# A change to a kernel

A Trainium2 kernel in raw Bass. Each change is traced through the code before it is run; then its result is given, and at the end why.

## The inputs

The reference program's inputs, by name, type and shape:

~~~text
x: float32 [2, 256, 256]
ctx_1024: float32 [2, 4096, 256]
mask_1x1xSxS2_bk1: bool [1, 1, 256, 4096]
L0_xattn_w_q: float32 [256, 256]
L0_xattn_b_q: float32 [256]
L0_xattn_w_k: float32 [256, 256]
L0_xattn_b_k: float32 [256]
L0_xattn_w_v: float32 [256, 256]
L0_xattn_b_v: float32 [256]
L0_xattn_w_o: float32 [256, 256]
L0_xattn_b_o: float32 [256]
L0_attn_Wq: float32 [256, 256]
L0_attn_Wk: float32 [256, 256]
L0_attn_Wv: float32 [512, 256]
L0_attn_Wg: float32 [512, 256]
L0_attn_Wo: float32 [256, 512]
L0_attn_gnorm_w: float32 [128]
L0_ffn_gate_w: float32 [256, 8]
L0_ffn_gate_b: float32 [8]
L0_ffn_expert_w: float32 [8, 256, 256]
L0_ffn_expert_b: float32 [8, 256]
~~~

## The kernel

This version passes the check below. Parts that the changes do not touch are left out, as marked.

~~~python
from contextlib import ExitStack, contextmanager
import numpy as np
import concourse.bass as bass
from concourse import mybir
F32 = mybir.dt.float32
BF16 = mybir.dt.bfloat16
I32 = mybir.dt.int32
U8 = mybir.dt.uint8
U16 = mybir.dt.uint16
ALU = mybir.AluOpType
ACT = mybir.ActivationFunctionType
AXX = mybir.AxisListType.X
AXXY = mybir.AxisListType.XY
P = 128
NB = 2
NQ = 256
D = 256
NKEY = 4096
NBLK = NKEY // P
NH, DK = 16, 16
QT = NQ // P
TT = NB * QT
KIN = D // P
KB = 7
CH = KB * P
HC = CH // 2
G = 4
NG = NH // G
STAGES = NB * NG
E1 = DK + 1
PADV = 32
# ... lines 32 to 38 left out
NPROD = len(K_PART)
MROW = NPROD * DK
COLS = 32
KROWS = MROW + 4
HF = P // DK
HIDDEN = -1e30
FLOOR_NEG = 1e20
ALL_HIDDEN = QT * (P // 2) * 257
RH, RDK, RDV = 4, 64, 128
NV = RH * RDV
NE = 8
# ... lines 50 to 53 left out
TILES = QT * G
NT = STAGES * TILES
NU = STAGES * KB
NVP = 4
PROBS = 6
# ... lines 59 to 62 left out
FIRST_TILES = 10
def tile_steps():
    out = []
    for m in range(NT):
        st, i = divmod(m, TILES)
# ... lines 68 to 71 left out
        else:
            out.append(KB * (st - 1) - 4 + KB * i // TILES)
    return out
TILE_STEP = tile_steps()
# ... lines 76 to 85 stand in the diff
A0, QB, S0, OB, XB = 0, 2, 4, 6, 7
XB_USES = [("rows", 0)]
for n_ in range(NU):
    XB_USES += [("out", OUT_AT[n_])] if n_ in OUT_AT else []
# ... lines 90 to 98 stand in the diff
       "combined": STAGES, "hide_ready": 1, "pad_taken": 1, "masks_loaded": 32, "ctx_loaded0": 16, "ctx_loaded1": 16,
       "mrows_loaded0": 8 * STAGES, "mrows_loaded1": 8 * STAGES,
       "k_stacked0": 96, "k_stacked1": 96, "k_stacked2": 96, "k_stacked3": 96,
       "dve_chain": DVE_CHAIN}
# ... lines 103 to 109 stand in the diff
SIDE_AT = {what: n for n, what in enumerate(SIDES)}
TB, SIDE = 0, 2
AT_BANKS = (0, 1, 5, 6)
TWO_BANKS = 6
# ... lines 114 to 119 stand in the diff
    def __init__(self, sems, it, loop):
        self.sems, self.it, self.loop = sems, it, loop
        self.ring = GENERAL_RING if loop else RING
# ... lines 123 to 125 left out
    def at(self, name, n):
        return self.sems[name], (self.it * PER[name] + n if self.loop else n)
    def key(self, name, n):
        if self.loop:
            return self.at(name, n + 1)
# ... lines 131 to 145 stand in the diff
    with ExitStack() as ctx:
# ... lines 147 to 151 left out
        identb = sb("identb", [P, P], BF16)
# ... lines 153 to 156 left out
        xnT = sb("xnT", [P, KIN, TT * P])
        wq = sb("wq", [P, KIN, D])
        wk = sb("wk", [P, KIN, D])
# ... lines 160 to 163 left out
        bk = sb("bk", [P, KIN])
# ... lines 165 to 175 left out
        blocks = sb("blocks", [P, NBLK])
# ... lines 177 to 193 left out
        x1 = mask_room[:, 0:TT * D].rearrange("p (t c) -> p t c", t=TT)
        x2 = mask_room[:, TT * D:2 * TT * D].rearrange("p (t c) -> p t c", t=TT)
        ctxT = sb("ctxT", [P, NB, KIN, CH])
# ... lines 197 to 201 left out
        k_full = sb("k_full", [P, 2, CH])
        kpart = sb("kpart", [P, KIN, 3, CH], BF16)
        kstack = sb("kstack", [P, NB, NH, CH], BF16)
        qstack = sb("qstack", [P, NH, NB, NQ], BF16)
        vals = sb("vals", [P, NB, KB, VROW])
        prob = sb("prob", [P, PROBS, 2 * NQ])
# ... lines 208 to 214 left out
        mpart = sb("mpart", [P, 2, QT, 4, G], BF16)
# ... lines 216 to 222 left out
        nwts = sb("nwts", [P, TT, NE])
# ... lines 224 to 226 left out
        wT = sb("wT", [NE, TT, P])
# ... lines 228 to 248 left out
        w_exp = [ctx_room[:, 0:NE * D].rearrange("p (e n) -> p e n", e=NE),
                 kpart_room[:, 0:2 * NE * D].bitcast(F32).rearrange("p (e n) -> p e n", e=NE)]
# ... lines 251 to 264 left out
        bank = ctx.enter_context(nc.psum_tensor("bank", [P, 8, 512], F32))
        xbank_b = bank[:, XB, :].bitcast(BF16)
# ... lines 267 to 276 left out
        only = Chunk({n: sem(n) for n in [*(n for n in PER if n not in LOOP_ONLY), *("first_k_" + n for n in ("hi", "taken", "mid", "cut"))]}, 0, False)
# ... lines 278 to 292 left out
        def _(sp):
# ... lines 294 to 326 left out
            def load_rows(c, st):
                b, g = divmod(st, NG)
                sp.wait_ge(*c.at("mrows_ready", st + 1))
                sp.dma_start(qstack[MROW:KROWS, G * g:G * g + G, b, :], mrows[:, st % 2, :]).then_inc(c[f"mrows_loaded{st % 2}"], 16)
            def late_weights():
                sp.dma_start(w_ret[:, :, :], a["w_ret"].rearrange("(c p) n -> p c n", p=P)).then_inc(s["late_loaded"], 16)
                sp.dma_start(w_reto[:, :, :], a["w_reto"].rearrange("(c p) n -> p c n", p=P)).then_inc(s["late_loaded"], 16)
# ... lines 334 to 363 left out
            with sp.If(fast > 0):
# ... lines 365 to 383 stand in the diff
                stack_second_batch()
# ... lines 385 to 455 left out
                pool.tensor_copy(kpart[:, f, 0, :], full).then_inc(c["k_hi"], 1)
# ... lines 457 to 459 left out
                pool.tensor_tensor(full, full, kpart[:, f, 0, :], ALU.subtract).then_inc(c["k_rest"], 1)
# ... lines 461 to 463 left out
                pool.tensor_copy(kpart[:, f, 1, :], full).then_inc(c["k_mid"], 1)
# ... lines 465 to 467 left out
                pool.tensor_tensor(kpart[:, f, 2, :], full, kpart[:, f, 1, :], ALU.subtract).then_inc(c["k_cut"], 1)
# ... lines 469 to 542 left out
        def _(pe):
# ... lines 544 to 558 left out
            def queries(n):
# ... lines 560 to 563 left out
                out = bank[:, S0 + 1, f * NQ:(f + 1) * NQ] if b else bank[:, QB + f, 0:NQ]
                for i in range(KIN):
                    mm = pe.matmul(out, wq[:, i, f * P:(f + 1) * P], xnT[:, i, b * NQ:(b + 1) * NQ], start=(i == 0), stop=(i == KIN - 1),
# ... lines 567 to 575 stand in the diff
                return c.at("max_read", n + 1)
            def take_pair(c, kind, n):
                at = c.ring_at[kind, n]
                if at >= 2:
                    if c.loop:
                        settle(pe)
                    pe.wait_ge(*release(c, *c.ring[at - 2]))
                return c.pair(kind, n)
            def keys_half(c, n, h):
                b, f = divmod(n, KIN)
                if c.loop:
                    settle(pe)
                if n == 0 and h == 0 and not c.loop:
                    pe.wait_ge(s["ctx_half"], 16)
# ... lines 590 to 606 stand in the diff
                        mm = pe.matmul(out[:, (k - blocks[0]) * D:(k - blocks[0] + 1) * D], ctxT[:, b, i, k * P:(k + 1) * P], wv[:, i, :],
                                       start=(i == 0), stop=(i == KIN - 1))
                mm.then_inc(c["v_ready"], 1)
            def values(c, n):
                if n == 0:
                    pe.wait_ge(s["wv_loaded"], 16)
                if n >= 2:
                    pe.wait_ge(*c.at("v_evac", n - 1))
# ... lines 615 to 621 stand in the diff
                qt, j = divmod(i, G)
# ... lines 623 to 651 left out
            def take_last_bank(c, kind, st):
                n = XB_AT[kind, st]
                if n:
                    if c.loop:
                        settle(pe)
                    kind, st = XB_USES[n - 1]
                    pe.wait_ge(*c.at("mrows_ready" if kind == "rows" else "combined", st + 1))
# ... lines 659 to 665 left out
            def first_rows():
                pe.wait_ge(*only.at("max_cut", 1))
                pe.wait_ge(*only.at("v_evac", NVP))
                pe.wait_ge(s["odd_counted"], 1)
                pe.wait_ge(s["ident_ready"], 16 + 1)
                for half_, where in enumerate((XB, OB)):
                    for hh in range(2):
                        for qt in range(QT):
                            mm = pe.matmul(bank[MROW:KROWS, where, hh * NQ + qt * P:hh * NQ + (qt + 1) * P],
# ... lines 675 to 686 stand in the diff
                pe.wait_ge(*c.at("outT_ready", st + 1))
                take_last_bank(c, "out", st)
                for qt in range(QT):
                    mm = pe.transpose(bank[:, XB, qt * P:(qt + 1) * P], outT[:, st % 2, qt * P:(qt + 1) * P], ident[:, :])
                mm.then_inc(c["out_turned"], 1)
            def scores(c, u, jj):
# ... lines 693 to 707 stand in the diff
                        for j4 in range(0, P, COLS):
                            mm = pe.matmul(out[j4:j4 + COLS, hh * NQ:(hh + 1) * NQ], kstack[0:KROWS, b, h, kt * P + j4:kt * P + j4 + COLS],
                                           qstack[0:KROWS, h, b, :], start=True, stop=True, tile_position=(0, j4), skip_group_check=True)
# ... lines 711 to 713 left out
                if c.loop:
                    mm = pe.matmul(out, identb[:, :], hide_k[:, kt, :].unsqueeze(1).to_broadcast([P, 2, NQ]),
                                   start=False, stop=True, skip_group_check=True)
                mm.then_inc(c["score_ready"], 1)
            def weighted(c, u):
                st, kt = divmod(u, KB)
                b, g = divmod(st, NG)
                if kt == 0 and st:
                    pe.wait_ge(*c.at("outT_ready", st))
                pe.wait_ge(*c.at("prob_ready", 2 * u + 2))
                for j in range(G):
                    e = (G * g + j) * E1
                    mm = pe.matmul(bank[32 * j:32 * j + PADV, OB, 0:NQ], vals[:, b, kt, e:e + PADV],
                                   prob[:, (2 * u + j // 2) % PROBS, (j % 2) * NQ:(j % 2 + 1) * NQ], start=(kt == 0), stop=(kt == KB - 1),
                                   tile_position=(0, 32 * j), skip_group_check=True)
                mm.then_inc(c["prob_used"], 1)
            def steps(c):
                for n in range(NU):
# ... lines 732 to 743 left out
                    for m in tiles:
# ... lines 745 to 766 stand in the diff
            turns, sides = [], []
            def turn(kind, t, out, src, blocks, width=P):
                assert TURNS[len(turns)] == (kind, t)
                before = len(turns) - 1 if len(turns) < TWO_BANKS else len(turns)
                if before > 0:
                    pe.wait_ge(s["turn_taken"], before)
                for f in range(blocks):
                    mm = pe.transpose(out[:, f * P:(f + 1) * P], src[:, f * width:(f + 1) * width], ident[:, :])
                mm.then_inc(s["turned"], 1)
                turns.append((kind, t))
            def taken(kind, t):
# ... lines 778 to 787 stand in the diff
                for c in range(KIN):
                    mm = pe.matmul(bank[:, AT_BANKS[t], 0:D], xnT[:, c, t * P:(t + 1) * P], wo[:, c, :], start=(c == 0), stop=(c == KIN - 1))
                mm.then_inc(s["o_ready"], 1)
# ... lines 791 to 793 left out
            def turn_xn(kind, t):
                pe.wait_ge(s[kind + "_ready"], t + 1)
                turn(kind, t, bank[:, turn_bank(kind, t), :], xn[:, t, :], KIN)
            def project_ret(t, m, halves=(0, 1)):
                taken("n2", t)
                if t:
                    pe.wait_ge(s[("rope_read", "v_taken", "gated_ready")[m]], t)
                for c in halves:
                    mm = pe.matmul(bank[:, 2 + m, :], xnT[:, c, t * P:(t + 1) * P], w_ret[:, c, m * 512:(m + 1) * 512],
                                   start=(c == 0), stop=(c == KIN - 1))
                if KIN - 1 in halves:
                    mm.then_inc(s["proj_ready"], 1)
            def turn_first_half():
                pe.wait_ge(s["late_loaded"], 16 * 10)
# ... lines 808 to 835 stand in the diff
                project_ret(0, 2, (1,))
                attention_out(2)
# ... lines 838 to 859 left out
                def ret_values(r):
# ... lines 861 to 869 left out
                    pe.matmul(late_, w[:, P:2 * P], v_tok[:, 2 * b, cols], start=True, stop=False)
# ... lines 871 to 883 stand in the diff
                    pe.wait_ge(s["rope_read"], TT)
                    out = side("ro", t)
                    for c in range(4):
                        mm = pe.matmul(out[:, 0:D], yT[:, c, t * P:(t + 1) * P], w_reto[:, c, :], start=(c == 0), stop=(c == 3))
                    mm.then_inc(s["side_ready"], 1)
                def turn_y(t):
                    pe.wait_ge(s["y_ready"], RH * (t + 1))
                    turn("y", t, bank[:, TB, :], y_tok[:, t, :], 4)
                def logits(t):
# ... lines 893 to 896 left out
                    mm.then_inc(s["side_ready"], 1)
                def pair(t, pr, halves=(0, 1)):
                    m = t * (NE // 2) + pr
                    if m >= len(PAIR_BANKS) and 0 in halves:
                        pe.wait_ge(s["pair_read"], 2 * (m - len(PAIR_BANKS) + 1))
                    for c in halves:
                        mm = pe.matmul(bank[:, PAIR_BANKS[m % 4], :], xnT[:, c, t * P:(t + 1) * P],
                                       w_exp[c][:, 2 * pr:2 * pr + 2, :], start=(c == 0), stop=(c == KIN - 1),
# ... lines 905 to 928 stand in the diff
                pair(0, 0)
# ... lines 930 to 949 left out
                pair(2, 0)
                logits(3)
# ... lines 952 to 964 stand in the diff
                shown = shown_late.rearrange("p t k -> p (t k)")
# ... lines 966 to 973 left out
            def odd_sums():
                pe.wait_ge(s["early_summed"], 2)
                pe.wait_ge(s["uneven"], 1)
# ... lines 977 to 984 stand in the diff
            values(only, 0)
# ... lines 986 to 1014 left out
            with pe.If(fast < 1):
# ... lines 1016 to 1023 left out
                with each_window(pe, count) as c:
                    for n in range(NB * KIN):
# ... lines 1026 to 1032 stand in the diff
                    turn_rows(c, 0)
                    steps(c)
# ... lines 1035 to 1037 left out
                turn_at(0)
                turn_at(1)
# ... lines 1040 to 1046 stand in the diff
            act.dma_start(ident[:, :], a["ident"]).then_inc(s["ident_ready"], 16)
            act.dma_start(bk[:, :], a["bk"]).then_inc(s["bias_loaded"], 16)
# ... lines 1049 to 1052 left out
            act.copy(identb[:, :], ident[:, :]).then_inc(s["ident_ready"], 1)
# ... lines 1054 to 1065 left out
            def turn_out(b):
                act.wait_ge(s["xnT_ready"], b + 1)
                act.copy(xnT[:, :, b * NQ:(b + 1) * NQ], bank[:, S0, :].rearrange("p (f q) -> p f q", f=KIN)).then_inc(s["xnT_evac"], 1)
# ... lines 1069 to 1075 left out
            def queries_out(n):
# ... lines 1077 to 1079 left out
                act.activation(q_rest[:, n, :], src, ACT.Identity, bias=bq4[:, f:f + 1]).then_inc(s["q_taken"], 1)
            def keys_half_out(c, n, h):
                f = n % KIN
                act.wait_ge(*c.at("k_ready", 2 * n + h + 1))
                if c.loop:
                    settle(act)
                if n >= 2 and h == 0:
# ... lines 1087 to 1105 stand in the diff
            def rows_out(c, st):
                act.wait_ge(*c.at("rows_turned", st + 1))
                if st >= 2:
                    if c.loop:
# ... lines 1110 to 1115 stand in the diff
                    settle(act)
                    act.wait_ge(*c.at("scaled", st - 3))
                act.activation(alpha[:, st % 4, :], mdiff[:, st % 2, :], ACT.Exp).then_inc(c["alpha_ready"], 1)
            def outputs_out(c, st):
                act.wait_ge(*c.at("prob_used", KB * (st + 1)))
                if st >= 2:
                    if c.loop:
                        settle(act)
                    act.wait_ge(*c.at("out_turned", st - 1))
                act.copy(outT[:, st % 2, :], bank[:, OB, 0:NQ]).then_inc(c["outT_ready"], 1)
            def exps(c, n):
                u, jj = divmod(n, 2)
# ... lines 1128 to 1131 left out
                    act.wait_ge(*c.at("prob_used", u - 2))
# ... lines 1133 to 1154 stand in the diff
                            old_weight(c, ROWS_AT[n])
                outputs_out(c, STAGES - 1)
            takes = TURNS[:2 * QT]
            def take_turn(kind, t, out, src, **how):
                assert TURNS[len(takes)] == (kind, t)
                act.wait_ge(s["turned"], len(takes) + 1)
                act.activation(out, src, ACT.Identity if "bias" in how else ACT.Copy, **how).then_inc(s["turn_taken"], 1)
                takes.append((kind, t))
# ... lines 1163 to 1168 left out
            def tail_of_all():
# ... lines 1170 to 1177 left out
                def take_qk(t):
                    take_turn("qk", t, qkT[:, :, t * P:(t + 1) * P], bank[:, TB, :].rearrange("p (f q) -> p f q", f=4))
                def squares_of(t):
                    act.wait_ge(s["ret_ready"], RH * (t // QT + 1))
                    if t >= 2:
                        act.wait_ge(s["sq_ready"], RH * (t - 1))
# ... lines 1184 to 1186 left out
                def take_y(t):
                    take_turn("y", t, yT[:, :, t * P:(t + 1) * P], bank[:, TB, :].rearrange("p (f q) -> p f q", f=4), scale=gn[:, 0:1])
                def gate_exp(t):
# ... lines 1190 to 1196 stand in the diff
                    if t:
                        take_qk(t - 1)
# ... lines 1199 to 1202 left out
                take_qk(TT - 2)
# ... lines 1204 to 1211 stand in the diff
                take_xn("n3", 0)
                take_xn("n3", 1)
# ... lines 1214 to 1221 left out
                take_xn("n3", 2)
                take_xn("n3", 3)
# ... lines 1224 to 1235 stand in the diff
            count_hidden()
            keys_out(only, 1)
# ... lines 1238 to 1263 left out
            with act.If(fast < 1):
                act.wait_ge(s["pad_spread"], 1)
                act.copy(pads[:, :], bank[:, OB, 0:NCH]).then_inc(s["pad_copied"], 1)
                act.wait_ge(s["more_ready"], 2)
                count = act.value_load(n_windows[0:1, 0:1], min_val=1, max_val=NCH)
                with each_window(act, count) as c:
# ... lines 1270 to 1276 stand in the diff
                    old_weight(c, 0)
# ... lines 1278 to 1281 left out
        def _(dve):
            count = {"dve_pre": 0, "dve_post": 0, "roots": 0}
            def then(which, ins, wait=True):
# ... lines 1285 to 1318 left out
            dve.memset(mpart[:, :, :, 0, :], 1.0).then_inc(s["rows_of_one"], 1)
            dve.memset(qstack[MROW:KROWS, :, 0, :].bitcast(F32), TWO_ONES).then_inc(s["rows_of_one"], 1)
            first_layernorm(0)
            dve.wait_ge(s["bias_loaded"], 32)
            rest = k_full[:, 0, :]
            for h in range(2):
                part = slice(h * HC, (h + 1) * HC)
                if h:
# ... lines 1327 to 1333 stand in the diff
            dve.wait_ge(*only.key("k_mid", 0))
            dve.tensor_tensor(kpart[:, 0, 2, :], rest, kpart[:, 0, 1, :], ALU.subtract).then_inc(only["first_k_cut"], 1)
            part = qparts[0][:, :, 0:NQ]
            dve.wait_ge(s["q0_hi"], 1)
            dve.scalar_tensor_tensor(q_rest[:, 0, :], bank[:, QB, 0:NQ], bq4[:, 0:1], part[:, 0, :], ALU.add, ALU.subtract).then_inc(s["q0_taken"], 1)
            dve.wait_ge(s["q0_taken"], 1)
            dve.tensor_copy(part[:, 1, :], q_rest[:, 0, :]).then_inc(s["q0_mid"], 1)
# ... lines 1341 to 1400 left out
                dve.tensor_reduce(cneg[:, st % 2, i:i + 1], bank[:, pair:pair + 2, 0:HC], AXXY, ALU.max, negate=True).then_inc(c["max_read"], 1)
# ... lines 1402 to 1420 left out
                dve.tensor_tensor(mp[:, :, 3, :], mrest[:, :, :], mp[:, :, 2, :], ALU.subtract).then_inc(c["max_cut"], 1)
# ... lines 1422 to 1424 left out
            def combine(c, st):
                src = bank[:, XB, 0:NQ].rearrange("p (i e) -> p i e", e=PADV)[:, :, 0:E1]
                if c.loop:
# ... lines 1428 to 1430 left out
                    dve.tensor_tensor(acc[:, st, :, :], acc[:, st, :, :], src, ALU.add).then_inc(c["combined"], 1)
                else:
# ... lines 1433 to 1436 left out
                    dve.tensor_copy(acc[:, st, :, :], src).then_inc(c["combined"], 1)
            def steps(c):
# ... lines 1439 to 1452 stand in the diff
                        take_stream()
                combine(c, STAGES - 1)
                dve.wait_ge(*c.at("combined", STAGES))
# ... lines 1456 to 1462 left out
            def take_attention():
                dve.wait_ge(s["wo_loaded"], 32)
                for t in range(QT):
                    dve.wait_ge(s["turned"], TURN_AT["at", t] + 1)
                    src = bank[:, turn_bank("at", t), :]
                    dve.tensor_scalar(xnT[:, 0, t * P:(t + 1) * P], src[:, 0:P], bv[:, 0:1], None, ALU.add).then_inc(s["at_half"], 1)
                    dve.tensor_scalar(xnT[:, 1, t * P:(t + 1) * P], src[:, P:2 * P], bv[:, 1:2], None, ALU.add).then_inc(s["turn_taken"], 1)
# ... lines 1470 to 1480 left out
            def tail_of_all():
# ... lines 1482 to 1495 left out
                def rope_first(t):
                    if t >= 2:
                        dve.wait_ge(s["turned"], TURN_AT["qk", t - 2] + 1)
                    post(dve.tensor_tensor(rotated(t)[:, :, 0, :], c4[:, :, 0, :], s4[:, :, 1, :], ALU.subtract), False)
                def rope_second(t):
                    dve.tensor_tensor(rotated(t)[:, :, 1, :], c4[:, :, 1, :], s4[:, :, 0, :], ALU.add).then_inc(s["rope_ready"], 1)
# ... lines 1502 to 1513 left out
                def decay_weights(r):
                    dve.wait_ge(s["att_ready"], r + 1)
                    if r >= 2:
                        dve.wait_ge(s["ret_ready"], r - 1)
                    dve.tensor_tensor(attn[:, r % 2, :], bank[:, 5 + r % 2, 0:3 * P], decay[:, r % RH, :], ALU.mult).then_inc(s["att_done"], 1)
# ... lines 1519 to 1531 left out
                def second_stream(b, between=()):
                    tiles = range(QT * b, QT * b + QT)
# ... lines 1534 to 1540 stand in the diff
                def gate_logits(b):
                    tiles = range(QT * b, QT * b + QT)
                    both = slice(QT * b, QT * b + QT)
                    for t in tiles:
                        n_ = SIDE_AT["logit", t] + 1
                        dve.wait_ge(s["side_ready"], n_)
                        dve.tensor_tensor(glog[:, t, :], bank[:, SIDE, 0:NE], gb_row[:, :], ALU.add).then_inc(s["side_taken"], 1)
                    dve.wait_ge(s["side_taken"], n_)
                    dve.tensor_reduce(gmax[:, both], glog[:, both, :], AXX, ALU.max, negate=True).then_inc(s["neg_max"], 1)
                def gate_weights(b):
# ... lines 1551 to 1560 left out
                    dve.tensor_tensor(nwts[:, both, :], gexp[:, both, :], wide(3), ALU.mult).then_inc(s["w_ready"], 1)
                    dve.wait_ge(s["w_ready"], b + 1)
# ... lines 1563 to 1570 stand in the diff
                    n_ = SIDE_AT["bias", t] + 1
# ... lines 1572 to 1581 stand in the diff
                decay_weights(RH + 1)
                second_stream(0, [lambda: None, lambda: decay_weights(RH + 2), lambda: decay_weights(RH + 3)])
# ... lines 1584 to 1668 left out
~~~

## The check

Each version is built for the chip and then run in the instruction-level simulator with its race detector on. The run must end, and the outputs must be finite and agree with the reference within bounds. A version can fail by a data race, a semaphore race, a deadlock, NaN or inf, wrong values, a read of memory that it has not written, or a refusal by the build. The simulator fills memory that was never written with NaN and refuses most reads of bytes that still belong to an earlier tile.

## Change 1, to the kernel above

~~~diff
--- before.py
+++ after.py
@@ -76,10 +76,10 @@
 TILES_AT = {n: [m for m in range(NT) if TILE_STEP[m] == n] for n in range(-1, NU)}
 LAST_TILE = [TILE_STEP[st * TILES + TILES - 1] for st in range(STAGES)]
 ROWS_AT = {LAST_TILE[st] + (2 if st > 1 else 1): st for st in range(1, STAGES)}
-OUT_AT = {KB * (st + 1) + 1: st for st in range(STAGES - 1)}
-LATER = {1: ("v", 0), 3: ("v", 1), 5: ("v", 2), 7: ("v", 3), 12: ("k", 3), 14: ("kb", 3)}
+OUT_AT = {KB * (st + 1) + (2 if st == STAGES - 2 else 1): st for st in range(STAGES - 1)}
+LATER = {10: ("k", 3), 12: ("v", 0), 18: ("v", 1)}
 RING = [("k", 0)] + [("m", m) for m in range(FIRST_TILES)]
-GENERAL_RING = [("k", 0), ("k", 1), ("k", 2), ("k", 3)] + [("v", n) for n in range(NVP)] + [("m", m) for m in range(FIRST_TILES)]
+GENERAL_RING = [("k", 0), ("k", 1), ("k", 2), ("k", 3), ("v", 0), ("v", 1)] + [("m", m) for m in range(FIRST_TILES)]
 for n_ in range(NU):
     RING += [("m", m) for m in TILES_AT[n_]] + ([LATER[n_]] if n_ in LATER else [])
     GENERAL_RING += [("m", m) for m in TILES_AT[n_]]
@@ -90,9 +90,9 @@
     XB_USES += [("rows", ROWS_AT[n_])] if n_ in ROWS_AT else []
 XB_USES += [("out", STAGES - 1)]
 XB_AT = {what: n for n, what in enumerate(XB_USES)}
-AT_TURNED = 46
+LAST_STEPS = max(TILE_STEP) + 1
 DVE_CHAIN = 5 * STAGES
-PER = {"k_ready": 8, "k_hi": 4, "k_rest": 4, "k_taken": 4, "k_mid": 4, "k_cut": 4, "v_ready": 2 * NVP, "v_evac": 2 * NVP,
+PER = {"k_ready": 8, "k_hi": 4, "k_rest": 4, "k_taken": 4, "k_mid": 4, "k_cut": 4, "v_ready": NVP + 2, "v_evac": NVP + 2,
        "max_ready": NT, "max_read": NT, "diff_ready": STAGES,
        "max_cut": STAGES, "alpha_ready": STAGES, "rows_turned": STAGES, "mrows_ready": STAGES, "score_ready": 2 * NU,
        "prob_ready": 2 * NU, "prob_used": NU, "outT_ready": STAGES, "out_turned": STAGES, "scaled": STAGES,
@@ -103,7 +103,7 @@
 LOOP_ONLY = ("diff_ready", "alpha_ready", "scaled", "hide_ready", "pad_taken", "masks_loaded")
 TURNS = [("at", 0), ("at", 1), ("n2", 0), ("n2", 1), ("at", 2), ("at", 3), ("qk", 0), ("n2", 2), ("qk", 1),
          ("n2", 3), ("qk", 2), ("qk", 3), ("y", 0), ("y", 1), ("n3", 0), ("n3", 1), ("w", 0),
-         ("y", 2), ("y", 3), ("w", 1), ("n3", 2), ("n3", 3), ("w", 2), ("w", 3)]
+         ("y", 2), ("y", 3), ("w", 1), ("n3", 2), ("n3", 3), ("w", 2)]
 SIDES = [("ro", 0), ("ro", 1), ("logit", 0), ("logit", 1), ("bias", 0), ("ro", 2), ("ro", 3), ("bias", 1),
          ("logit", 2), ("logit", 3), ("bias", 2), ("bias", 3)]
 TURN_AT = {what: n for n, what in enumerate(TURNS)}
@@ -114,6 +114,8 @@
 def turn_bank(kind, t):
     n = TURN_AT[kind, t]
     return n % 2 if n < TWO_BANKS else TB
+def side_bank(kind, t):
+    return RET_BANKS[0] if (kind, t) == ("ro", 1) else SIDE
 PAIR_BANKS = (5, 6, 1, 7)
 RET_BANKS = (1, 7, 3, 4)
 class Chunk:
@@ -131,15 +133,20 @@
         return self.at(name, n) if n else (self.sems["first_" + name], 1)
     def stacked(self, n):
         return self.at(f"k_stacked{n}", 96 if self.loop else 96 + 16)
+    def rows_carried(self, st):
+        return self.loop or 1 < st < STAGES - 1
     def rows_loaded(self, st):
-        n = st // 2 + 1 - (not self.loop)
-        return self.at(f"mrows_loaded{st % 2}", 16 * n) if n else self.at("mrows_ready", st + 1)
+        if not self.rows_carried(st):
+            return self.at("mrows_ready", st + 1)
+        return self.at(f"mrows_loaded{st % 2}", 16 * (st // 2 + self.loop))
     def pair(self, kind, n):
         return A0 + 2 * (self.ring_at[kind, n] % 2)
-    def key_bank(self, n, h):
-        if n in (1, 2) and not self.loop:
-            return S0 + h
-        return self.pair("kb" if n == 3 and h and not self.loop else "k", n) + h
+    def key_banks(self, n):
+        return S0 if n in (1, 2) and not self.loop else self.pair("k", n)
+    def score_bank(self, u, jj):
+        return (QB if u >= LAST_STEPS and u % 2 == 0 and not self.loop else S0) + jj
+    def lag(self, n):
+        return 2 if n >= LAST_STEPS and not self.loop else 1
     def value_bank(self, n):
         return (S0 if self.loop else OB) + n % 2
 def build(nc, a):
@@ -365,19 +372,19 @@
                 stack_second_batch()
                 stack_keys(only, 2)
                 stack_edges(2, only["k_stacked2"])
+                late_weights()
                 load_rows(only, 2)
-                late_weights()
-                load_rows(only, 3)
                 stack_keys(only, 3)
                 stack_edges(3, only["k_stacked3"])
                 late_constants()
+                load_rows(only, 3)
                 load_rows(only, 4)
                 sp.wait_ge(*only.key("k_taken", 3))
-                sp.wait_ge(*only.at("v_evac", 2 * NVP))
+                sp.wait_ge(*only.at("v_evac", NVP + 2))
                 sp.wait_ge(*only.stacked(2))
                 sp.wait_ge(*only.stacked(3))
                 late_experts()
-                for st in range(5, STAGES):
+                for st in range(5, STAGES - 1):
                     load_rows(only, st)
                 write_out()
             with sp.If(fast < 1):
@@ -567,9 +574,7 @@
                                    skip_group_check=True)
                 mm.then_inc(s["q_ready"], 1)
             def release(c, kind, n):
-                if kind == "k" and n == 3 and not c.loop:
-                    return s["k2_half"], 2
-                if kind in ("k", "kb"):
+                if kind == "k":
                     return c.key("k_taken", n)
                 if kind == "v":
                     return c.at("v_evac", NVP + n + 1)
@@ -590,17 +595,14 @@
                 else:
                     pe.wait_ge(*c.at(f"ctx_loaded{b}", 16))
                 for i in range(KIN):
-                    mm = pe.matmul(bank[:, c.key_bank(n, h), 0:HC], wk[:, i, f * P:(f + 1) * P], ctxT[:, b, i, h * HC:(h + 1) * HC],
+                    mm = pe.matmul(bank[:, c.key_banks(n) + h, 0:HC], wk[:, i, f * P:(f + 1) * P], ctxT[:, b, i, h * HC:(h + 1) * HC],
                                    start=(i == 0), stop=(i == KIN - 1))
                 mm.then_inc(c["k_ready"], 1)
             def keys(c, n):
-                if c.loop or n == 0:
+                if c.loop or n in (0, 3):
                     take_pair(c, "k", n)
                 for h in range(2):
                     keys_half(c, n, h)
-            def late_keys(kind):
-                take_pair(only, kind, 3)
-                keys_half(only, 3, int(kind == "kb"))
             def value_blocks(c, b, blocks, out):
                 for k in blocks:
                     for i in range(KIN):
@@ -615,7 +617,7 @@
                 value_blocks(c, 0, range(2 * n, min(2 * n + 2, KB)), bank[:, c.value_bank(n), :])
             def later_values(c, n):
                 pair = take_pair(c, "v", n)
-                value_blocks(c, 1, range(2 * n, min(2 * n + 2, KB)), bank[:, pair, :])
+                value_blocks(c, 1, range(4 * n, min(4 * n + 4, KB)), bank[:, pair:pair + 2, :].rearrange("p b k -> p (b k)"))
             def max_tile(c, m):
                 st, i = divmod(m, TILES)
                 b, g = divmod(st, NG)
@@ -675,12 +677,12 @@
                                            mpart[:, 0, qt, :, 2 * half_ + hh], identb[:, :], start=True, stop=True,
                                            tile_position=(0, MROW), skip_group_check=True)
                     mm.then_inc(only["rows_turned"] if half_ else s["rows_begun"], 1)
-            def second_rows():
-                pe.wait_ge(*only.at("max_cut", 2))
-                take_last_bank(only, "rows", 1)
+            def straight_rows(st):
+                pe.wait_ge(*only.at("max_cut", st + 1))
+                take_last_bank(only, "rows", st)
                 for j in range(G):
                     for qt in range(QT):
-                        mm = pe.transpose(xbank_b[MROW:KROWS, j * NQ + qt * P:j * NQ + (qt + 1) * P], mpart[:, 1, qt, :, j], identb[:, :],
+                        mm = pe.transpose(xbank_b[MROW:KROWS, j * NQ + qt * P:j * NQ + (qt + 1) * P], mpart[:, st % 2, qt, :, j], identb[:, :],
                                           tile_position=(0, MROW))
                 mm.then_inc(only["rows_turned"], 1)
             def turn_outputs(c, st):
@@ -693,15 +695,17 @@
                 st, kt = divmod(u, KB)
                 b, g = divmod(st, NG)
                 n = 2 * u + jj
-                if n >= 2:
-                    pe.wait_ge(*c.at("prob_ready", n - 1))
+                if u == LAST_STEPS and not c.loop:
+                    pe.wait_ge(*c.at("max_read", NT))
+                elif n >= 2:
+                    pe.wait_ge(*c.at("prob_ready", n + 1 - 2 * c.lag(u)))
                 elif c.loop:
                     pe.wait_ge(*c.at("v_evac", NVP))
                 elif jj == 0:
                     pe.wait_ge(s["k2_half"], 1)
                 else:
                     pe.wait_ge(*c.key("k_taken", 2))
-                out = bank[:, S0 + jj, :]
+                out = bank[:, c.score_bank(u, jj), :]
                 for hh in range(2):
                     h = G * g + 2 * jj + hh
                     if not c.loop:
@@ -745,22 +749,19 @@
                         max_tile(c, m)
                     if n in LATER and not c.loop:
                         kind, i = LATER[n]
-                        if kind == "v":
-                            later_values(c, i)
-                        else:
-                            late_keys(kind)
-                    if n:
+                        (keys if kind == "k" else later_values)(c, i)
+                    if n >= LAST_STEPS and not c.loop:
+                        last_steps(n)
+                    if n and not (n == LAST_STEPS and not c.loop):
                         if n == NU // NB + 1:
-                            pe.wait_ge(*c.at("v_evac", 2 * NVP))
-                        weighted(c, n - 1)
+                            pe.wait_ge(*c.at("v_evac", NVP + 2))
+                        weighted(c, n - c.lag(n))
                     if n in OUT_AT:
                         turn_outputs(c, OUT_AT[n])
-                    if n in ROWS_AT and ROWS_AT[n] == 1 and not c.loop:
-                        second_rows()
+                    if n in ROWS_AT and not c.rows_carried(ROWS_AT[n]):
+                        straight_rows(ROWS_AT[n])
                     elif n in ROWS_AT:
                         turn_rows(c, ROWS_AT[n])
-                    if not c.loop:
-                        last_steps(n)
                 if c.loop:
                     weighted(c, NU - 1)
                     turn_outputs(c, STAGES - 1)
@@ -778,10 +779,10 @@
                 pe.wait_ge(s["turn_taken"], TURN_AT[kind, t] + 1)
             def side(kind, t):
                 assert SIDES[len(sides)] == (kind, t)
-                if sides:
+                if sides and side_bank(kind, t) == SIDE:
                     pe.wait_ge(s["side_taken"], len(sides))
                 sides.append((kind, t))
-                return bank[:, SIDE, :]
+                return bank[:, side_bank(kind, t), :]
             def attention_out(t):
                 pe.wait_ge(s["wo_loaded"], 32)
                 taken("at", t)
@@ -808,28 +809,32 @@
                 turn_xn("n2", 0)
                 turn_xn("n2", 1)
             def last_steps(n):
-                if n == AT_TURNED:
-                    pe.wait_ge(*only.at("max_read", NT))
+                if n == LAST_STEPS + 2:
                     turn_at(0)
                     turn_at(1)
-                elif n in (AT_TURNED + 1, AT_TURNED + 2):
-                    attention_out(n - AT_TURNED - 1)
-                elif n == NU - 3:
+                elif n == LAST_STEPS + 4:
+                    attention_out(0)
+                elif n == LAST_STEPS + 5:
+                    attention_out(1)
+                elif n == NU - 2:
                     turn_first_half()
-                elif n == NU - 2:
+                elif n == NU - 1:
+                    pe.wait_ge(*only.at("prob_ready", 2 * NU - 3))
                     project_ret(0, 0, (0,))
-                elif n == NU - 1:
-                    project_ret(0, 0, (1,))
             def tail_of_all(c):
                 def turn_qk(t):
                     pe.wait_ge(s["rope_ready"], t + 1)
                     turn("qk", t, bank[:, TB, :], qk_rot[:, t % 2, :], 4)
                 if not c.loop:
+                    project_ret(0, 0, (1,))
+                    weighted(c, NU - 2)
+                    project_ret(0, 1, (0,))
                     weighted(c, NU - 1)
-                project_ret(0, 1, (0,))
-                if not c.loop:
+                    project_ret(0, 1, (1,))
                     turn_outputs(c, STAGES - 1)
-                project_ret(0, 1, (1,))
+                else:
+                    project_ret(0, 0)
+                    project_ret(0, 1)
                 project_ret(0, 2, (0,))
                 turn_at(2)
                 turn_at(3)
@@ -871,13 +876,16 @@
                     pe.matmul(late_, w[:, 2 * P:3 * P], v_tok[:, 2 * b + 1, cols],
                               start=False, stop=True).then_inc(s["ret_ready"], 1)
                 ret_scores(0)
-                for r in range(1, RH):
+                ret_scores(1)
+                project_ret(TT - 1, 0)
+                ret_values(0)
+                for r in range(2, RH):
                     ret_scores(r)
                     ret_values(r - 1)
                 ret_values(RH - 1)
-                for m in range(3):
-                    project_ret(TT - 1, m)
+                project_ret(TT - 1, 1)
                 turn_qk(TT - 1)
+                project_ret(TT - 1, 2)
                 ret_scores(RH)
                 def retention_out(t):
                     taken("y", t)
@@ -905,24 +913,32 @@
                                        skip_group_check=True)
                     if KIN - 1 in halves:
                         mm.then_inc(s["pair_ready"], 1)
+                def last_two():
+                    for i in range(2):
+                        m = TT * NE // 2 - 1 + i
+                        pe.wait_ge(s["pair_read"], 2 * (m - len(PAIR_BANKS) + 1))
+                        for c in range(KIN):
+                            mm = pe.matmul(bank[:, PAIR_BANKS[m % 4], 0:D], xnT[:, c, (TT - 1) * P:TT * P], w_exp[c][:, NE - 2 + i, :],
+                                           start=(c == 0), stop=(c == KIN - 1))
+                        mm.then_inc(s["pair_ready"], 1)
                 def turn_weights(t):
                     pe.wait_ge(s["w_ready"], t // QT + 1)
-                    turn("w", t, bank[0:NE, TB, :], nwts[:, t, :], 1, NE)
+                    turn("w", t, bank[0:NE, TB, :], nwts[:, t:t + (QT if t == QT else 1), :].rearrange("p t e -> p (t e)"), QT if t == QT else 1, NE)
                 def biases(t):
-                    taken("w", t)
+                    taken("w", min(t, QT))
                     out = side("bias", t)
                     pe.matmul(out[:, 0:D], wT[:, t, :], b_exp[:, :], start=True, stop=True).then_inc(s["side_ready"], 1)
+                ret_scores(RH + 1)
                 turn_y(0)
-                ret_scores(RH + 1)
                 turn_y(1)
                 retention_out(0)
+                retention_out(1)
                 ret_values(RH)
-                retention_out(1)
                 for r in range(RH + 2, NB * RH):
                     ret_scores(r)
                     ret_values(r - 1)
+                turn_xn("n3", 0)
                 ret_values(NB * RH - 1)
-                turn_xn("n3", 0)
                 turn_xn("n3", 1)
                 logits(0)
                 pe.wait_ge(s["att_done"], NB * RH)
@@ -952,13 +968,13 @@
                 pair(2, 1)
                 pair(2, 2)
                 turn_weights(2)
-                turn_weights(3)
                 biases(2)
                 pair(2, 3)
                 pair(3, 0)
                 biases(3)
-                for pr in range(1, 4):
-                    pair(3, pr)
+                pair(3, 1)
+                pair(3, 2)
+                last_two()
             def odd_late():
                 pe.wait_ge(*only.at("v_evac", NVP - 1))
                 pe.wait_ge(s["odd_ready"], 1)
@@ -977,8 +993,10 @@
                 pe.matmul(bank[0:1, OB, ODD_ALL:ODD_SUMS], minus[:, :], early_sums[:, :], start=True, stop=True,
                           skip_group_check=True).then_inc(s["odd_summed"], 1)
             pe.wait_ge(s["wk_loaded"], 16)
-            keys(only, 0)
+            take_pair(only, "k", 0)
+            keys_half(only, 0, 0)
             turn_first(0)
+            keys_half(only, 0, 1)
             queries(0)
             queries(1)
             keys(only, 1)
@@ -1026,7 +1044,7 @@
                         keys(c, n)
                     for n in range(NVP):
                         values(c, n)
-                    for n in range(NVP):
+                    for n in range(2):
                         later_values(c, n)
                     for m in range(FIRST_TILES):
                         max_tile(c, m)
@@ -1040,7 +1058,6 @@
                 attention_out(0)
                 attention_out(1)
                 turn_first_half()
-                project_ret(0, 0)
                 tail_of_all(c)
         @block.scalar
         def _(act):
@@ -1087,19 +1104,21 @@
                     act.wait_ge(*c.key("k_cut", n - 2))
                     if c.loop:
                         settle(act)
-                ins = act.activation(k_full[:, n % 2, h * HC:(h + 1) * HC], bank[:, c.key_bank(n, h), 0:HC], ACT.Identity, bias=bk[:, f:f + 1])
+                ins = act.activation(k_full[:, n % 2, h * HC:(h + 1) * HC], bank[:, c.key_banks(n) + h, 0:HC], ACT.Identity, bias=bk[:, f:f + 1])
                 if h:
                     ins.then_inc(c["k_taken"], 1)
-                elif n >= 2 and not c.loop:
+                elif n == 2 and not c.loop:
                     ins.then_inc(s["k2_half"], 1)
             def keys_out(c, n):
                 for h in range(2):
                     keys_half_out(c, n, h)
             def values_out(c, n):
                 act.wait_ge(*c.at("v_ready", n + 1))
-                b, i = divmod(n, NVP)
-                blocks = range(2 * i, min(2 * i + 2, KB))
-                src = bank[:, c.pair("v", i) if b else c.value_bank(i), :]
+                if n < NVP:
+                    b, blocks, src = 0, range(2 * n, min(2 * n + 2, KB)), bank[:, c.value_bank(n), :]
+                else:
+                    pair = c.pair("v", n - NVP)
+                    b, blocks, src = 1, range(4 * (n - NVP), min(4 * (n - NVP) + 4, KB)), bank[:, pair:pair + 2, :].rearrange("p b k -> p (b k)")
                 nk = len(blocks)
                 act.copy(vals[:, b, blocks[0]:blocks[0] + nk, 0:NH * E1].rearrange("p k (h e) -> p k h e", e=E1)[:, :, :, 0:DK],
                          src[:, 0:nk * D].rearrange("p (k h d) -> p k h d", k=nk, h=NH)).then_inc(c["v_evac"], 1)
@@ -1110,6 +1129,11 @@
                         settle(act)
                     act.wait_ge(*c.rows_loaded(st - 2))
                 act.copy(mrows[:, st % 2, :], xbank_b[0:4 * G, 0:NQ]).then_inc(c["mrows_ready"], 1)
+            def rows_straight_out(st):
+                b, g = divmod(st, NG)
+                act.wait_ge(*only.at("rows_turned", st + 1))
+                act.copy(qstack[MROW:KROWS, G * g:G * g + G, b, :], xbank_b[MROW:KROWS, :].rearrange("p (h q) -> p h q", h=G)
+                         ).then_inc(only["mrows_ready"], 1)
             def old_weight(c, st):
                 act.wait_ge(*c.at("diff_ready", st + 1))
                 if st >= 4:
@@ -1133,22 +1157,19 @@
                 if n == PROBS - 2:
                     act.wait_ge(s["q0_cut"], 1)
                     act.wait_ge(s["q_cut"], 3)
-                act.activation(prob[:, n % PROBS, :], bank[:, S0 + jj, :], ACT.Exp).then_inc(c["prob_ready"], 1)
+                act.activation(prob[:, n % PROBS, :], bank[:, c.score_bank(u, jj), :], ACT.Exp).then_inc(c["prob_ready"], 1)
             def steps(c):
                 for n in range(NU):
                     exps(c, 2 * n)
                     exps(c, 2 * n + 1)
                     if n in LATER and not c.loop:
                         kind, i = LATER[n]
-                        if kind == "v":
-                            values_out(c, NVP + i)
-                        else:
-                            keys_half_out(c, i, int(kind == "kb"))
-                    if n and n % KB == 0:
-                        outputs_out(c, n // KB - 1)
-                    if n in ROWS_AT and ROWS_AT[n] == 1 and not c.loop:
-                        act.wait_ge(*only.at("rows_turned", 2))
-                        act.copy(qstack[MROW:KROWS, G:2 * G, 0, :], xbank_b[MROW:KROWS, :].rearrange("p (h q) -> p h q", h=G)).then_inc(only["mrows_ready"], 1)
+                        (keys_out if kind == "k" else values_out)(c, i if kind == "k" else NVP + i)
+                    u = n + 1 - c.lag(n)
+                    if u and u % KB == 0:
+                        outputs_out(c, u // KB - 1)
+                    if n in ROWS_AT and not c.rows_carried(ROWS_AT[n]):
+                        rows_straight_out(ROWS_AT[n])
                     elif n in ROWS_AT:
                         rows_out(c, ROWS_AT[n])
                         if c.loop:
@@ -1190,7 +1211,8 @@
                     act.wait_ge(s["neg_max"], t // QT + 1)
                     act.activation(gexp[:, t, :], glog[:, t, :], ACT.Exp, bias=gmax[:, t:t + 1], accum_out=gsum[:, t:t + 1]).then_inc(s["exp_ready"], 1)
                 def take_weights(t):
-                    take_turn("w", t, wT[:, t, :], bank[0:NE, TB, 0:P])
+                    n = QT if t == QT else 1
+                    take_turn("w", t, wT[:, t:t + n, :], bank[0:NE, TB, 0:n * P].rearrange("e (t q) -> e t q", t=n))
                 take_at(2)
                 take_at(3)
                 for t in range(TT - 1):
@@ -1204,8 +1226,8 @@
                 squares_of(0)
                 squares_of(1)
                 take_v(TT - 1)
+                take_qk(TT - 1)
                 gate(TT - 1)
-                take_qk(TT - 1)
                 act.wait_ge(s["late_loaded"], 16 * 10)
                 take_y(0)
                 take_y(1)
@@ -1224,12 +1246,12 @@
                 gate_exp(2)
                 gate_exp(3)
                 take_weights(2)
-                take_weights(3)
             for h in range(2):
                 act.wait_ge(*only.at("k_ready", h + 1))
-                act.activation(kpart[:, 0, 0, h * HC:(h + 1) * HC], bank[:, only.key_bank(0, h), 0:HC], ACT.Identity,
+                act.activation(kpart[:, 0, 0, h * HC:(h + 1) * HC], bank[:, only.key_banks(0) + h, 0:HC], ACT.Identity,
                                bias=bk[:, 0:1]).then_inc(only["first_k_hi"] if h else s["k_half"], 1)
-            turn_out(0)
+                if h == 0:
+                    turn_out(0)
             queries_high()
             queries_out(1)
             first_row()
@@ -1270,7 +1292,7 @@
                     for n in range(NB * KIN):
                         keys_out(c, n)
                         settle(act)
-                    for n in range(2 * NVP):
+                    for n in range(NVP + 2):
                         values_out(c, n)
                         settle(act)
                     rows_out(c, 0)
@@ -1327,7 +1349,7 @@
                     dve.wait_ge(*only.key("k_hi", 0))
                 else:
                     dve.wait_ge(s["k_half"], 1)
-                ins = dve.scalar_tensor_tensor(rest[:, part], bank[:, only.key_bank(0, h), 0:HC], bk[:, 0:1], kpart[:, 0, 0, part], ALU.add, ALU.subtract)
+                ins = dve.scalar_tensor_tensor(rest[:, part], bank[:, only.key_banks(0) + h, 0:HC], bk[:, 0:1], kpart[:, 0, 0, part], ALU.add, ALU.subtract)
             ins.then_inc(only["first_k_taken"], 1)
             dve.wait_ge(*only.key("k_taken", 0))
             dve.tensor_copy(kpart[:, 0, 1, :], rest).then_inc(only["first_k_mid"], 1)
@@ -1439,14 +1461,14 @@
                 for n in range(NU):
                     for m in TILES_AT[n]:
                         take_maximum(c, m)
-                    if n == AT_TURNED - 3 and not c.loop:
+                    if n == LAST_STEPS and not c.loop:
                         dve.wait_ge(*c.at("combined", NG))
                         attention_tokens(0)
+                    if n == LAST_STEPS + 2 and not c.loop:
+                        take_attention()
                     if n in OUT_AT:
                         combine(c, OUT_AT[n])
-                    if n == AT_TURNED + 1 and not c.loop:
-                        take_attention()
-                    if n == AT_TURNED + 2 and not c.loop:
+                    if n == LAST_STEPS + 5 and not c.loop:
                         first_stream(0)
                         layernorms("dve_post", x1, range(QT), "n2_ready")
                     if n == NU - 2 and not c.loop:
@@ -1534,7 +1556,7 @@
                     for t in tiles:
                         n_ = SIDE_AT["ro", t] + 1
                         dve.wait_ge(s["side_ready"], n_)
-                        dve.tensor_tensor(x2[:, t, :], bank[:, SIDE, 0:D], x1[:, t, :], ALU.add).then_inc(s["side_taken"], 1)
+                        dve.tensor_tensor(x2[:, t, :], bank[:, side_bank("ro", t), 0:D], x1[:, t, :], ALU.add).then_inc(s["side_taken"], 1)
                     dve.wait_ge(s["side_taken"], n_)
                     dve.wait_ge(s["y_ready"], RH * QT * (b + 1))
                     layernorms("dve_post", x2, tiles, "n3_ready", between)
@@ -1563,8 +1585,12 @@
                 def add_experts(t, experts):
                     for e in experts:
                         m = t * (NE // 2) + e // 2
+                        lone = m == TT * NE // 2 - 1
+                        if lone:
+                            m += e % 2
                         dve.wait_ge(s["pair_ready"], m + 1)
-                        src = bank[:, PAIR_BANKS[m % 4], (e % 2) * D:(e % 2 + 1) * D]
+                        half_ = 0 if lone else e % 2
+                        src = bank[:, PAIR_BANKS[m % 4], half_ * D:(half_ + 1) * D]
                         dve.scalar_tensor_tensor(x_in[:, t, :], src, nwts[:, t, e:e + 1], x_in[:, t, :], ALU.mult, ALU.add).then_inc(s["pair_read"], 1)
                         dve.wait_ge(s["pair_read"], t * NE + e + 1)
                 def add_biases(t):
@@ -1572,10 +1598,14 @@
                     dve.wait_ge(s["side_ready"], n_)
                     dve.tensor_tensor(x_in[:, t, :], x2[:, t, :], bank[:, SIDE, 0:D], ALU.add).then_inc(s["side_taken"], 1)
                     dve.wait_ge(s["side_taken"], n_)
-                for r in range(RH):
-                    decay_weights(r)
+                decay_weights(0)
+                decay_weights(1)
                 rope_products(TT - 1)
-                norm_and_gate(0, [lambda: rope_first(TT - 1), lambda: rope_second(TT - 1)])
+                decay_weights(2)
+                rope_first(TT - 1)
+                decay_weights(3)
+                rope_second(TT - 1)
+                norm_and_gate(0)
                 dve.wait_ge(s["rope_ready"], TT)
                 gate_product(TT - 1)
                 decay_weights(RH)
~~~

### Trace

1. Diff walk, in order.
- OUT_AT moves stage 6 by one step. LATER and GENERAL_RING now hold k3 and two v uses. AT_TURNED becomes LAST_STEPS. PER of v_ready and v_evac becomes 6.
- TURNS drops ("w", 3). side_bank sends ("ro", 1) to bank 1.
- Chunk: rows_carried, rows_loaded, key_banks, score_bank and lag.
- SP: load_rows is reordered and stage 7 is no longer loaded; the v_evac wait is 6.
- PE: release, keys, two-bank later_values, straight_rows, the wait and bank in scores, the lag in steps, last_steps, the tail order, last_two, a joined weight turn, a split keys(0).
- ACT: matching keys, values, rows, exps, outputs and weights.
- DVE: positions in steps, the side bank, a lone expert pair, the decay order.

2. Constants. STAGES = 8, TILES = 8, NT = 64, NU = 56, KB = 7. The printed else branch gives, for st = 7 and i = 7, 7*6 - 4 + 49//8 = 38 + 6 = 44. The unseen lines 68 to 71 have room for the first ten tiles and for the rest of stage 1, where the else branch would go negative; the else branch serves the later stages. So LAST_STEPS = 45. ROWS_AT holds 11, 18, 25, 32, 39, 46 for stages 2 to 7. OUT_AT holds 8, 15, 22, 29, 36, 43, 51.

3. Rows. Carried stages are 2 to 6 in the fast path. rows_loaded gives 16, 16, 32, 32, 48, and SP loads 2, 4, 6 on semaphore 0 and 3, 5 on semaphore 1, so the totals reach 48 and 32. rows_out(2) and rows_out(3) wait on `mrows_ready` 1 and 2. Stage 7 transposes `mpart[:, 1, ...]` to 4 * 256 bf16 = 2048 bytes of XB, after `take_last_bank` waits for combined 6. ACT copies them to b = 1, heads 12 to 15, and makes mrows_ready 8. Scores of stage 7 begin at u = 49, three steps later. Closed.

4. Later values. Blocks 0 to 3 take 4 * 256 = 1024 fp32, which are the two banks of a pair; each matmul stays within one bank, as 2 * 256 = 512. The second use has blocks 4 to 6. v_evac reaches 6, matching the waits at n = 29 and on SP. `release` for v yields v_evac 4 + n + 1, which values_out makes. Closed by the v_evac increments.

5. Lag and prob_used. PE step 44 runs weighted(43), step 45 runs none, step 46 runs weighted(44), step 55 runs weighted(53), and the tail runs 54 and 55: every u once. ACT: n = 42 gives u = 42 and outputs_out(5); n = 50 gives u = 49 and outputs_out(6). PE weighted(49) at step 51 waits outT_ready 7, which is issued at ACT step 50. turn_outputs(6) comes at 51 on PE and combine(6) at 51 on DVE. prob slots: exps of u wait prob_used u - 2, that is weighted(u - 3), issued at PE step u - 1. No cycle appears.

6. Score banks. The code is `return (QB if u >= LAST_STEPS and u % 2 == 0 and not self.loop else S0) + jj`. By hand:
- u = 43: banks 4, 5. u = 44: banks 4, 5, since 44 < 45.
- u = 45: 45 is odd, so banks 4, 5.
- u = 46: banks 2, 3. u = 47: banks 4, 5. u = 55: banks 4, 5.
So u = 44 and u = 45 share banks 4 and 5.

7. Waits on those banks. For u = 44, jj = 0: n = 88, lag 1, wait prob_ready 87, which is the exp of n = 86 from bank 4: right. For u = 46, jj = 0: n = 92, lag 2, wait prob_ready 89, and banks 2, 3 are free after max_read 64. For u = 47: n = 94, wait prob_ready 91, the exp of n = 90 (u = 45) from bank 4: right. For u = 45 the first branch is taken: `if u == LAST_STEPS and not c.loop: pe.wait_ge(*c.at("max_read", NT))`, and the elif with prob_ready is skipped. The needed values would be 89 for jj = 0 and 90 for jj = 1.

8. Does something else order scores(45) behind exps 88 and 89? The latest printed prob_ready wait on PE is in weighted(43) at step 44: 2*43 + 2 = 88. That covers exps 0 to 87 only. weighted(44), which would wait for 90, comes at step 46, and step 45 has no weighted by `if n and not (n == LAST_STEPS and not c.loop)`. Old code issued weighted at every step and, in scores, waited prob_ready n - 1, here 89; the change removes that for this step.

9. Could max_read 64 imply the exps? It is incremented by the DVE tensor_reduce over the last max tile in a pair of banks 0 to 3. That reduce follows max_ready, a PE increment, and nothing printed in the DVE steps waits for prob_ready. Its earlier combine(5) at n = 43 follows the PE turn at step 43, before scores(44). ACT exp 88 is `act.activation(prob[:, n % PROBS, :], bank[:, c.score_bank(u, jj), :], ACT.Exp)`, reading bank 4 on its own queue. Lines 711 to 713 and 732 to 743 are left out, but the change does not touch them, and lines 693 to 707 show the bank wait as the one place where `scores` guards its PSUM reuse. So PE writes bank 4 while the ACT read of u = 44 is unordered with it; bank 5 with jj = 1 likewise. The PSUM page of the Trainium skill says a TensorE write and a ScalarE read of the same bank and quadrant at once are a collision, and that engines must be guarded by semaphore per bank. These outputs cover all four quadrants through COLS = 32 tiles.

10. Remaining places, briefly. The side bank for ("ro", 1) is bank 1, RET_BANKS[0]; ret users of it lie partly in omitted lines. Joined weights: nwts of two tiles gives 16 columns, but `turn` with blocks = 2 and width = 8 writes 8 partitions by 128 columns each, and take_weights reads 0:256 as two tiles: consistent. last_two: m = 15 and 16 map to banks 7 and 5, with waits pair_read 24 and 26; DVE reads m = 15 for e = 6 and 16 for e = 7 with half 0: consistent. attention at PE steps 47, 49 and 50 meets DVE steps 47 and 50: ordered by turn_taken, turned and o_ready.

11. Weighing. The row, value and weight changes close. The bank choice at step 45 has no printed wait for the readers of step 44, on every schedule in the fast path, and the detector does not need an actual overlap to see that. The build sees no illegal operand and no cycle was found. The forecast is an unordered PSUM access, PE scores(45) against the ACT exps of step 44.

Verdict before the run: it fails with a data race (chance of passing: 6 in 100).

### Result

The version failed with a data race.

~~~text
PsumBankConflict: PSUM bank conflict (core 0): PE WRITE(bank) and the earlier Activation READ(bank) both use PSUM bank 4, partitions 0-31, and nothing orders them: the earlier instruction is Activation instruction #140 and engine PE is only synchronized with Activation instructions through #139.
Prior Instruction I-5586 : ACT Activation wait:S[prob_used]>=42 out=[dt.float32@prob_set+2048:[[3072, 128], [1, 512]]] in=[dt.float32@bank_set+2048:[[4096, 128], [1, 512]], 0, 1, 0] func=ActivationFunctionType.Exp  update:S[prob_ready]++1
Current Instruction I-2521 :  PE Matmult wait:S[max_read]>=64 out=[dt.float32@bank_set+2048:[[4096, 32], [1, 256]]] in=[dt.bfloat16@qstack_set+4352:[[8192, 100], [1, 256]], dt.bfloat16@kstack_set+21888:[[28672, 100], [1, 32]]] start_tensor_calc=True stop_tensor_calc=True tile_size=(128, 32) tile_position=(0, 0) 
~~~

## Trying a fix

Steps 7 to 9 found this: the PE write waiting `max_read` 64 is `scores(45)` on bank 4; the earlier ACT read, waiting `prob_used` 42, is exp 88. Step 45 needs `prob_ready` 89 and 90; flipping the bank parity instead would put u = 55 under `project_ret`'s bank 2.

~~~diff
--- before.py
+++ after.py
@@ -698,4 +698,5 @@
                 if u == LAST_STEPS and not c.loop:
                     pe.wait_ge(*c.at("max_read", NT))
+                    pe.wait_ge(*c.at("prob_ready", n - 1))
                 elif n >= 2:
                     pe.wait_ge(*c.at("prob_ready", n + 1 - 2 * c.lag(u)))
~~~

For n = 90 and 91 the added wait asks for `prob_ready` 89 and 90, the exps that read banks 4 and 5 at u = 44. Those exps need only `prob_used` 42, given at PE step 42, so no cycle arises. Banks 2 and 3 at u = 46 stay behind `max_read` 64. The main risk is a second fault in the tail, where the reuse of bank 1 for ("ro", 1) rests on left-out lines; the printed order there looks sound. Chance of passing: 77 in 100.

The patched version passed the check.

The run confirms that the added wait orders the bank reuse; it was not made on a chip. The patch cures the fault and gives up the overlap of `scores(45)` with the same-bank exps of step 44. "Those exps need only `prob_used` 42" is too narrow: they also need the scores of u = 44 that they read. The judgement on ("ro", 1) guessed at left-out lines; no run tested that hunk alone.

## Why change 1 failed

The PSUM page of the Trainium skill gives the rule: TensorE writes and ScalarE reads of one bank and quadrant must be ordered. Before the change, `pe.wait_ge(*c.at("prob_ready", n - 1))` did this at every u after 0. On a chip the outputs can be wrong through a collision or through scores overwritten before the exp. How often the timing does so was not run.

The trace in hindsight. The forecast was right; steps 6 to 8 decided it.

Step 5 is false in "that is weighted(u - 3), issued at PE step u - 1": for u up to 46 it is issued at step u - 2, for example `weighted(41)` at step 42 for u = 44; u - 1 holds only from u = 47.

Step 8 is false in "Old code issued weighted at every step": `if n:` excluded step 0, so it ran at steps 1 to 55.

Step 2 is false in saying that the else branch would go negative for the rest of stage 1: it is negative for i = 2 to 4 only, and gives 0, 1 and 2 for i = 5, 6 and 7. The maximum of 44 does not depend on this.

Step 2's maximum of 44 and step 9's denial of other waits rested partly on left-out lines. The failing run settles both. Step 10's "ordered by turn_taken" also rested on omitted code; the first message does not test it, and the patched version's pass shows no fault there.

To carry over. When a change moves PSUM writes to other banks or replaces the wait before them, find for each write the last access by another engine to the same bank and quadrant, and a wait that orders that access first. Where the banks alternate by parity from a threshold, compute the threshold's parity and list the banks and waits of the steps just before, at and after it.
